# A change to a kernel

A Trainium2 kernel in raw Bass. Each change is traced through the code before it is run; then its result is given, and at the end why.

## The inputs

From the reference program:

~~~python
kernel_name = 'mk_seq_preln_d4_jaxref_r8_244b53'
~~~

The reference program's inputs, by name, type and shape:

~~~text
L0_attn_x: float32 [1, 2048, 128]
L0_attn_W_Q: float32 [16, 64, 128]
L0_attn_b_Q: float32 [16, 64]
L0_attn_W_K: float32 [16, 64, 128]
L0_attn_b_K: float32 [16, 64]
L0_attn_W_V: float32 [16, 64, 128]
L0_attn_b_V: float32 [16, 64]
L0_attn_W_O: float32 [16, 128, 64]
L0_attn_b_O: float32 [128]
L0_ffn_wg: float32 [128, 8]
L0_ffn_W: float32 [8, 128, 128]
L0_ffn_b: float32 [8, 128]
L1_attn_w_q: float32 [128, 1024]
L1_attn_w_k: float32 [128, 1024]
L1_attn_w_v: float32 [128, 1024]
L1_attn_w_u: float32 [1024, 128]
L1_attn_b_u: float32 [128]
L1_ffn_W_r: float32 [128, 128]
L1_ffn_W_k: float32 [128, 128]
L1_ffn_W_v: float32 [128, 128]
L1_ffn_mu_r: float32 [128]
L1_ffn_mu_k: float32 [128]
L2_attn_q_weight: float32 [128, 16, 8]
L2_attn_v_weight: float32 [128, 16, 8]
L2_attn_out_w: float32 [128, 128]
L2_attn_out_b: float32 [128]
L2_ffn_W1: float32 [512, 128]
L2_ffn_b1: float32 [512]
L2_ffn_W2: float32 [128, 512]
L2_ffn_b2: float32 [128]
L3_attn_ext_w1: float32 [5, 128, 64]
L3_attn_ext_b1: float32 [5, 64]
L3_attn_ext_w2: float32 [5, 64]
L3_attn_ext_b2: float32 [5]
L3_attn_qkv_w: float32 [128, 3072]
L3_attn_out_w: float32 [1024, 128]
L3_attn_out_b: float32 [128]
L3_attn_faw: float32 [16, 5]
L3_ffn_w1: float32 [512, 128]
L3_ffn_b1: float32 [512]
L3_ffn_w2: float32 [128, 512]
L3_ffn_b2: float32 [128]
~~~

## The kernel

This version passes the check below. Parts that the changes do not touch are left out, as marked.

~~~python
from contextlib import ExitStack
import numpy as np
import concourse.bass as bass
from concourse import mybir
F32 = mybir.dt.float32
F32R = mybir.dt.float32r
BF16 = mybir.dt.bfloat16
ALU = mybir.AluOpType
ACT = mybir.ActivationFunctionType
AX = mybir.AxisListType
P = 128
T = 2048
D = 128
# ... lines 14 to 16 left out
TPC = CH // P
# ... lines 18 to 22 left out
FF = 512
NJ = FF // P
# ... lines 25 to 33 left out
SCA, SCB, MAXB, OUT, MISC = 0, 2, 4, 6, 7
SLOT_BANK = (MISC, SCB, SCB + 1)
RING = 8
def at_least(engine, sem, value):
    if not (isinstance(value, int) and value <= 0):
        engine.wait_ge(sem, value)
def head(h2):
    return slice(h2 * DH, (h2 + 1) * DH)
class Layer:
    def __init__(self, n, causal, scale, biased, featured):
        self.n, self.causal, self.scale = n, causal, scale
        self.biased, self.featured = biased, featured
        self.loads = 2 if biased else 1
        self.rows = 4 if featured else 0
# ... lines 48 to 56 left out
        self.sums = []
        for k, (c, two) in enumerate(self.steps):
            (_, qa, _), (_, qb, _) = two
            if k == self.first[c]:
                self.sums.append([("pair", qb)] + ([("copy", qb)] if qb else []))
            else:
                self.sums.append([("one", 0, qa), ("one", 1, qb)])
        self.sums_to = [0]
        for ops in self.sums:
            self.sums_to.append(self.sums_to[-1] + len(ops))
        self.NS = self.sums_to[-1]
        self.base = 0 if causal else 1
        self.units = []
        if featured:
            self.units.append([("tile0",)])
        room, seg = 0, None
        for t in range(NT):
            blocks = (t + 2) // 2 if causal else NT // 2
            b = 0
            while b < blocks:
                if room == 0:
                    self.units.append([])
                    room = TPC
                n_ = min(room, blocks - b)
                self.units[-1].append(("seg", t, (TPC - room) * P, b, n_, b == 0, b + n_ == blocks))
# ... lines 82 to 85 left out
        self.U = len(self.units)
        self.relus_to, self.tops_to = [0], [0]
        for u in self.units:
            plain = u[0][0] == "tile0"
            self.relus_to.append(self.relus_to[-1] + (0 if plain else 1))
            self.tops_to.append(self.tops_to[-1] + (1 if plain else 2 * len(u)))
        self.NR, self.NTOP = self.relus_to[-1], self.tops_to[-1]
        self.cuts_to = [0]
        for u in self.units:
# ... lines 95 to 97 left out
        full = [u for u in range(self.U) if self.units[u][0][0] != "tile0"]
        self.unit_at = {u: last_at - (len(full) - 1 - n_) for n_, u in enumerate(full)}
        if featured:
# ... lines 101 to 115 left out
        self.jobs = [(g - self.G, sl, kind, c) for (g, sl), (kind, c) in zip(qk_at, self.qk)]
        self.jobs += [(g - self.G, sl, "V", c) for c, (g, sl) in enumerate(v_at)]
        self.jobs += [(g, sl, "mt", c) for c, (g, sl) in enumerate(mt_at)]
        self.jobs += [(g, sl, "den", c) for c, (g, sl) in enumerate(den_at)]
        self.jobs += [(g, sl, "op", c) for c, (g, sl) in enumerate(op_at)]
        early = [u for u in range(self.U) if self.unit_at[u] < 0]
        mts = [c for c, (g, _) in enumerate(mt_at) if g < 0]
        self.opening, units = [], list(early)
        ahead = 2 if causal else 5
        others = self.qk[ahead:] + [("V", c) for c in range(NC)]
        for kind, c in self.qk[:ahead]:
            self.opening.append(("job", kind, c))
        if featured:
            self.opening.append(("unit", units.pop(0)))
        while units or others or mts:
            while mts and (not units or units[0] >= self.chunk_units(mts[0])):
                self.opening.append(("job", "mt", mts.pop(0)))
            ready = not others or all(self.qk_needed(g[1]) <= 8 - sum(o[0] != "V" for o in others)
                                      for u in units[:1] for g in self.units[u])
            if units and ready:
                self.opening.append(("unit", units.pop(0)))
            if others:
                self.opening.append(("job", *others.pop(0)))
        self.n_open = len(early)
        self.mul_at = [(g + 2, c) for c, (g, _) in enumerate(den_at)]
        self.inv_at = [(g + 1, c) for c, (g, _) in enumerate(den_at)]
        self.out_at = [(k // 2, c) for c, k in enumerate(self.end)]
        self.X = self.G * PAIRS + 1
        self.stat_at = [(g + 1, c) for c, (g, _) in enumerate(op_at) if c < NC - 1]
        self.norm_at = [(max(self.G, g + 2), c) for c, (g, _) in enumerate(op_at) if c < NC - 1]
    def main(self, x):
        return x < self.G * PAIRS
    def units_in(self, x):
        if not 0 <= x < self.G * PAIRS:
            return []
# ... lines 151 to 157 stand in the diff
            return []
        return sorted((sl, kind, n, c) for g, sl, kind, c in self.jobs for n in range(PAIRS)
                      if g + self.G * n == x and not (kind in ("den", "op") and self.closing(n, c)))
    def closing(self, n, c):
        return n == PAIRS - 1 and c == NC - 1
    def norms_in(self, table, x):
        g = x - self.G * (PAIRS - 1)
        return [c for at, c in table if at == g or (g > self.G and at > self.G)]
    def due(self, table, x):
        return [(n, c) for g, c in table for n in range(PAIRS)
                if g + self.G * n == x and not (table is not self.out_at and self.closing(n, c))]
    def opening_items(self):
        jobs, units = 0, 0
        for item in self.opening:
            if item[0] == "job":
                yield (*item, jobs % 4)
                jobs += 1
            else:
                yield (*item, None, MAXB + 2 * (units % 2))
                units += 1
    def qk_index(self, kind, c):
        return self.qk.index((kind, c))
    def qk_needed(self, t):
        last = t // TPC if self.causal else NC - 1
        return max([self.qk_index("Q", t // TPC)] + [self.qk_index("K", c) for c in range(last + 1)]) + 1
    def chunk_units(self, c):
        return max(u for u, segs in enumerate(self.units) for g in segs
# ... lines 185 to 195 left out
def program(nc, a, out):
    with ExitStack() as ctx:
        def sb(name, shape, dt=F32):
# ... lines 199 to 233 left out
        before = sb("before", [P, P])
# ... lines 235 to 242 left out
        wexp = sb("wexp", [P, E_EXP, D])
# ... lines 244 to 274 left out
        ps = ctx.enter_context(nc.psum_tensor("ps", [P, 8, CH], F32))
        def bank(b):
            return ps[:, b, :]
        def excess_of(slot):
            return over2 if slot else over
# ... lines 280 to 292 left out
        A = [{k: sem(f"{k}_{L.n}") for k in (
# ... lines 294 to 300 left out
            "md_ready",
            "relu_ready",
            "mb_ready",
            "top_ready",
# ... lines 305 to 309 left out
            "p_ready",
# ... lines 311 to 323 left out
        A[2]["bias_in"] = sem("bias_in")
# ... lines 325 to 341 left out
        F = [{k: sem(f"{k}_{n}") for k in ("h_psum", "h_ready", "f_psum", "f_used")} for n in range(2)]
# ... lines 343 to 365 left out
        def _(sp):
# ... lines 367 to 371 left out
            def attention(L):
# ... lines 373 to 381 left out
                def load_bias(h, p):
                    for h2 in range(2):
                        sp.dma_start(bT[p][h2 * TPC:(h2 + 1) * TPC, :, :],
                                     brow_dram[bass.ds(2 * h + h2, 1), :].rearrange("o (c r q) -> (o r) c q", c=NC, r=TPC))\
                            .then_inc(s["bias_in"], 16)
                        sp.dma_start(auxQ[p][h2 * DH + ROW_B:h2 * DH + ROW_B + 2, :],
                                     bparts_dram[bass.ds(2 * h + h2, 1), :, :].rearrange("o m t -> (o m) t"))\
                            .then_inc(s["bias_in"], 16)
                def max_rows(h, c, p):
                    sp.wait_ge(s["mt_ready"], NC * h + c + 1)
                    at_least(sp, s["mrow_done"], 64 * (NC * h + c))
# ... lines 393 to 408 left out
                def cycle(x):
# ... lines 410 to 418 left out
                    if L.main(x) and g == 1 and n + 1 < PAIRS and L.featured:
                        at_least(sp, s["st_ready"], 2 * K * n)
                        load_bias(n + 1, 1 - n % 2)
                    if L.main(x) and g == 5 and n + 1 < PAIRS:
                        at_least(sp, s["op_ready"], NC * n)
                        load_out(n + 1, 1 - n % 2)
                    for _, kind, m, c in L.jobs_in(x):
                        if kind == "mt":
# ... lines 427 to 429 left out
                def opening():
                    load_pair(0, 0)
                    load_out(0, 0)
                    if L.featured:
# ... lines 434 to 437 left out
                    for what, kind, c, b in L.opening_items():
                        if what == "job" and kind == "mt":
# ... lines 440 to 464 left out
        def _(pe):
# ... lines 466 to 473 left out
            def attention(L):
                s = A[L.n]
                K, U = L.K, L.U
                def mm(o, w, m, start, stop):
                    return pe.matmul(o, w, m, start=start, stop=stop, skip_group_check=True)
                def released(kind, h, c):
# ... lines 480 to 483 left out
                    elif kind == "mt":
# ... lines 485 to 489 left out
                def job(kind, h, c, p, b=MISC):
# ... lines 491 to 506 left out
                    elif kind == "mt":
                        pe.wait_ge(s["top_ready"], L.NTOP * h + L.tops_to[L.chunk_units(c)])
# ... lines 509 to 523 left out
                def scores(n, p, k, two):
                    c, tiles = L.steps[k]
                    j, q0, diag = tiles[two]
                    keys = slice(j * P, (j + 1) * P)
                    queries = slice(c * CH + q0, (c + 1) * CH)
                    for m, (kk, qq) in enumerate(((Kh, Qh), (Kh, Ql), (Kl, Qh))):
                        for h2 in range(2):
                            mm(ps[:, 2 * two + h2, q0:CH], kk[p][head(h2), keys], qq[p][head(h2), queries], m == 0, False)
                    for h2 in range(2):
                        ins = mm(ps[:, 2 * two + h2, q0:CH], auxK[head(h2), keys], auxQ[p][head(h2), queries], False, True)
                    ins.then_inc(s["st_ready"], 1)
                def tile0(h, p, b0=MAXB):
                    pe.wait_ge(s["hi_ready"], 8 * h + L.qk_needed(0))
                    at_least(pe, s["top_ready"], L.NTOP * h)
                    for h2 in range(2):
                        mm(ps[:, b0 + h2, 0:P], Qh[p][head(h2), 0:P], Kh[p][head(h2), 0:P], True, False)
                    for h2 in range(2):
                        ins = mm(ps[:, b0 + h2, 0:P], auxQ[p][head(h2), 0:P], mk0[head(h2), :], False, True)
                    ins.then_inc(s["mb_ready"], 1)
                def excess(h, p, u, b0):
                    for _, t, col, b, nb, _, ends in L.units[u]:
                        pe.wait_ge(s["hi_ready"], 8 * h + L.qk_needed(t))
                        pe.wait_ge(s["kd_ready"], NC * h + L.k_needed(t))
                        w = nb * P
                        masked = L.featured and b == 0
                        for h2 in range(2):
                            ins = mm(ps[:, b0 + h2, col:col + w], Qh[p][head(h2), t * P:(t + 1) * P],
                                     Kd[p][head(h2), b * P:b * P + w], True, not masked)
                        if masked:
                            for h2 in range(2):
                                ins = mm(ps[:, b0 + h2, col:col + P], auxQ[p][head(h2), t * P:(t + 1) * P],
# ... lines 555 to 561 stand in the diff
                        for h2 in range(2):
                            ins = mm(ps[:, b0 + h2, col:col + nb * P], Qh[p][head(h2), t * P:(t + 1) * P],
                                     tiles[head(h2), b:b + nb, L.base, :], True, not masked)
                        if masked:
                            for h2 in range(2):
                                ins = mm(ps[:, b0 + h2, col:col + nb * P], selq[head(h2), :], negb[head(h2), 0:nb * P], False, True)
                    ins.then_inc(s["mb_ready"], 1)
                def values(n, p, k):
                    c, tiles = L.steps[k]
                    if k == L.first[c]:
                        at_least(pe, s["o_ready"], NC * n + c)
                    pe.wait_ge(s["p_ready"], 2 * K * n + 2 * k + 2)
                    if tiles[1][2]:
                        pe.wait_ge(s["diag_cut"], NT * n + tiles[1][0] + 1)
                    for two, (j, q0, _) in enumerate(tiles):
                        e = 2 * ((2 * k + two) % RING)
                        for h2 in range(2):
                            ins = mm(ps[head(h2), OUT, q0:CH], V[p][:, j, head(h2)], work[:, e + h2, q0:CH],
                                     k == L.first[c] and two == 0, k + 1 == L.end[c] and two == 1)
                    ins.then_inc(s["pv_done"], 1)
                def row_block(x):
# ... lines 583 to 593 stand in the diff
                            pe.wait_ge(s["bias_in"], 64 * n + 64)
# ... lines 595 to 603 stand in the diff
                        if job_at[b] is not None:
# ... lines 605 to 631 stand in the diff
                            if sl == slot:
                                b = SLOT_BANK[sl]
                                if sl and L.main(x):
                                    pe.wait_ge(s["p_ready"], 4 * x + 4)
                                if job_at[b] is not None:
                                    released(*job_at[b])
                                job(kind, m, c, m % 2, b)
                                job_at[b] = (kind, m, c)
                    jobs(0)
                    for half in range(2):
                        if 0 < x <= L.G * PAIRS:
                            n, g = (x - 1) // L.G, (x - 1) % L.G
                            values(n, n % 2, 2 * g + half)
                        jobs(1 + half)
                def opening():
# ... lines 647 to 652 stand in the diff
                            if kind != "mt":
                                pe.wait_ge(yt_ready, NC * LN_OF[L.n] + c + 1)
                            if job_at[b] is not None:
                                released(*job_at[b])
                            job(kind, 0, c, 0, b)
                            job_at[b] = (kind, 0, c)
                        elif L.units[kind][0][0] == "tile0":
                            pe.wait_ge(s["bias_in"], 64)
                            tile0(0, 0, b)
                        else:
# ... lines 663 to 671 stand in the diff
                    n, c = PAIRS - 1, NC - 1
                    if job_at[MISC] is not None:
                        released(*job_at[MISC])
                    pe.wait_ge(s["acc_ready"], L.NS * PAIRS)
                    for t in range(TPC):
                        for h2 in range(2):
                            ins = mm(ps[:, MISC, 2 * t + h2:2 * t + h2 + 1], acc[:, c % 2, h2, t * P:(t + 1) * P], ones[:, 0:1],
                                     True, True)
                    ins.then_inc(s["den_psum"], 1)
                    pe.wait_ge(s["p_ready"], 2 * K * PAIRS)
                    pe.wait_ge(s["o_ready"], NC * PAIRS)
                    for t in range(TPC):
                        for h2 in range(2):
                            ins = mm(ps[:, SCA + h2, t * P:(t + 1) * P], oT[head(h2), c % 2, t * P:(t + 1) * P],
                                     wo[n % 2][head(h2), :], True, True)
                    ins.then_inc(s["op_ready"], 1)
                    for chunk in range(NC):
                        norm(NEXT_LN[L.n], chunk)
                job_at = [None] * 8
                opening()
# ... lines 692 to 697 left out
            def experts():
# ... lines 699 to 708 left out
                for c in range(NC):
                    at_least(pe, cT_ready, c - 1)
# ... lines 711 to 759 left out
            def l2_weight(m):
                at_least(pe, l2_ready, m)
# ... lines 762 to 847 left out
        def _(act):
# ... lines 849 to 861 left out
            def attention(L):
                s = A[L.n]
                K, U = L.K, L.U
                def copy_out(h, c):
                    act.wait_ge(s["pv_done"], K * h + L.end[c])
                    at_least(act, s["on_ready"], NC * h + c - 1)
                    act.activation(oT[:, c % 2, :], bank(OUT), ACT.Copy).then_inc(s["o_ready"], 1)
                def sums(h, c, b):
                    act.wait_ge(s["den_psum"], NC * h + c + 1)
                    at_least(act, s["comp_in"], 32 * (NC * h + c))
                    at_least(act, s["on_ready"], NC * h + c)
                    act.activation(den[:], bank(b), ACT.Copy).then_inc(s["den_ready"], 1)
                def job(kind, h, c, p, b=MISC):
                    if kind in ("Q", "K"):
                        act.wait_ge(s["proj_ready"], 8 * h + L.qk_index(kind, c) + 1)
                        dst, w = (Qh, 0) if kind == "Q" else (Kh, 1)
                        act.activation(dst[p][:, c * CH:(c + 1) * CH], bank(b), ACT.Identity,
                                       bias=bqk[:, p, w:w + 1]).then_inc(s["hi_ready"], 1)
                    elif kind == "V":
                        act.wait_ge(s["v_psum"], NC * h + c + 1)
                        act.activation(V[p][:, c * TPC:(c + 1) * TPC, :].rearrange("p t d -> p (t d)"), bank(b),
                                       ACT.Copy).then_inc(s["v_ready"], 1)
                    elif kind == "den":
                        sums(h, c, b)
                def cycle(x):
                    n, g = x // L.G, x % L.G
                    def jobs(slot):
                        for sl, kind, m, c in L.jobs_in(x):
                            if sl == slot:
# ... lines 891 to 896 stand in the diff
                            q0 = L.steps[2 * g + j // 2][1][j % 2][1]
                            e = tile % RING
                            act.wait_ge(s["st_ready"], tile + 1)
                            if tile >= RING:
                                m, k = (tile - RING) // (2 * K), (tile - RING) % (2 * K) // 2
                                act.wait_ge(s["acc_ready"], L.NS * m + L.sums_to[k + 1])
                                act.wait_ge(s["pv_done"], (tile - RING) // 2 + 1)
# ... lines 904 to 918 stand in the diff
                def opening():
                    for what, kind, c, b in L.opening_items():
                        if what == "job":
                            job(kind, 0, c, 0, b)
                        elif L.units[kind][0][0] != "tile0":
                            w = L.units[kind][-1][2] + L.units[kind][-1][4] * P
                            act.wait_ge(s["md_ready"], L.relus_to[kind] + 1)
                            act.activation(excess_of(int(b != MAXB))[:, :, 0:w], ps[:, b:b + 2, 0:w], ACT.Relu)\
                                .then_inc(s["relu_ready"], 1)
                opening()
                for at in range(L.X):
                    cycle(at)
                k = NEXT_LN[L.n]
                for c in L.norms_in(L.norm_at, L.X):
                    deviations(k, c)
                norm(k, 0)
                norm(k, 1)
                deviations(k, 3)
                norm(k, 2)
# ... lines 938 to 949 left out
            for c in range(NC):
# ... lines 951 to 953 left out
                act.activation(work[:, 12 + c, :], bank(2 + c % 2), ACT.Relu).then_inc(kr_ready, 1)
# ... lines 955 to 961 left out
            hidden(0, ACT.Relu)
# ... lines 963 to 982 left out
        def _(pool):
# ... lines 984 to 996 left out
            def attention(L):
# ... lines 998 to 1000 left out
                def differences(h, c):
                    p = h % 2
                    pool.wait_ge(s["hi_ready"], 8 * h + L.qk_index("K", c) + 1)
                    tiles = Kh[p][:].bitcast(F32).rearrange("p (n two k) -> p n two k", two=2, k=P)
                    pool.tensor_tensor(Kd[p][:, c * (CH // 2):(c + 1) * (CH // 2)].rearrange("p (n k) -> p n k", k=P),
                                       tiles[:, 2 * c:2 * c + 2, 1 - L.base, :], tiles[:, 2 * c:2 * c + 2, L.base, :],
                                       ALU.subtract).then_inc(s["kd_ready"], 1)
                def normalise(h, c):
                    pool.wait_ge(s["rden_in"], 32 * (NC * h + c + 1))
                    pool.wait_ge(s["o_ready"], NC * h + c + 1)
                    at_least(pool, s["op_ready"], NC * h + c)
                    pool.tensor_tensor(oN[:], oT[:, c % 2, :], rden[:], ALU.mult).then_inc(s["on_ready"], 1)
                def cut_unit(h, u, slot):
                    if L.cuts_to[u + 1] > L.cuts_to[u]:
                        pool.wait_ge(s["relu_ready"], L.NR * h + L.relus_to[u] + 1)
                        for _, t, col, b, nb, _, ends in L.units[u]:
                            if ends:
                                o = excess_of(slot)[:, :, col + (nb - 1) * P:col + nb * P]
                                last_alone = t % 2 == 0
                                pool.affine_select(o, none if last_alone else o, [[0, 2], [-1, P]], ALU.is_ge,
# ... lines 1021 to 1026 stand in the diff
                        for j in range(4):
                            tile = 4 * x + j
                            _, q0, diag = L.steps[2 * (x % L.G) + j // 2][1][j % 2]
                            if diag:
                                e = tile % RING
                                o = work[:, 2 * e:2 * e + 2, q0:q0 + P]
# ... lines 1033 to 1040 stand in the diff
                for what, u, c, b in L.opening_items():
                    if what == "unit":
                        cut_unit(0, u, int(b != MAXB))
                    elif u == "K":
                        differences(0, c)
                biased(OBIAS_OF[L.n], LN_OF[L.n])
                for at in range(L.X):
                    cycle(at)
            def biased(n, k):
                for c in range(NC):
                    pool.wait_ge(yn_ready, k * NT + (c + 1) * TPC)
                    xs = x[:, c * TPC:(c + 1) * TPC, :]
                    pool.tensor_tensor(xs, xs, obias[:, n:n + 1, :].to_broadcast([P, TPC, D]), ALU.add).then_inc(xb_ready, 1)
            zero, low = pool.to_reg(0.0), pool.to_reg(-BIG)
            pool.wait_ge(weights_ready, 1)
            attention(LAYERS[0])
            attention(LAYERS[1])
            biased(2, 4)
            biased(3, 5)
            attention(LAYERS[2])
            biased(5, 7)
        @block.vector
        def _(dve):
# ... lines 1064 to 1068 left out
            def variances(c):
                tiles = range(c * TPC, (c + 1) * TPC)
                ts = slice(c * TPC, (c + 1) * TPC)
                for t in tiles:
                    ins = dve.bn_stats(stats[:, t, :], x[:, t, :])
                link(ins)
                for t in tiles:
                    ins = dve.bn_aggr(mv[:, t, :], stats[:, t, :])
                link(ins)
                dve.tensor_scalar(stats[:, ts, 0], mv[:, ts, 1], EPS, None, ALU.add).then_inc(var_ready, 1)
# ... lines 1079 to 1085 left out
            def attention(L):
                s = A[L.n]
                K, U = L.K, L.U
                def job(kind, h, c, p, b=MISC):
                    cols = slice(c * CH, (c + 1) * CH)
                    if kind in ("Q", "K"):
                        dve.wait_ge(s["hi_ready"], 8 * h + L.qk_index(kind, c) + 1)
                        hi, lo, w = (Qh[p], Ql[p], 0) if kind == "Q" else (Kh[p], Kl[p], 1)
                        dve.scalar_tensor_tensor(lo[:, cols], bank(b), bqk[:, p, w:w + 1], hi[:, cols].bitcast(F32),
                                                 ALU.add, ALU.subtract).then_inc(s["lo_ready"], 1)
                    elif kind == "mt":
                        top = ps[0:2 * TPC, b, 0:P]
                        dve.wait_ge(s["mt_psum"], NC * h + c + 1)
                        if L.featured:
                            dve.wait_ge(s["bias_in"], 64 * h + 64)
# ... lines 1101 to 1105 left out
                        at_least(dve, s["mrow_done"], 64 * (NC * h + c - 1))
# ... lines 1107 to 1109 left out
                    elif kind == "op":
# ... lines 1111 to 1114 left out
                        dve.tensor_tensor(xs, xs, bank(b).rearrange("p (t d) -> p t d", d=D), ALU.add)\
# ... lines 1116 to 1119 left out
                def sums_of(x):
                    n, g = x // L.G, x % L.G
                    return [(n, k, m) for k in (2 * g, 2 * g + 1) for m in range(len(L.sums[k]))]
                def add(n, k, m):
                    c, tiles = L.steps[k]
                    slots = [2 * ((2 * K * n + 2 * k + two) % RING) for two in range(2)]
                    op = L.sums[k][m]
                    if op[0] == "pair":
                        q0 = op[1]
                        at_least(dve, s["den_psum"], NC * n + c - 1)
                        dve.wait_ge(s["p_ready"], 2 * K * n + 2 * k + 2)
                        if tiles[1][2]:
                            dve.wait_ge(s["diag_cut"], NT * n + tiles[1][0] + 1)
                        dve.tensor_tensor(acc[:, c % 2, :, q0:CH], work[:, slots[0]:slots[0] + 2, q0:CH],
                                          work[:, slots[1]:slots[1] + 2, q0:CH], ALU.add).then_inc(s["acc_ready"], 1)
                    elif op[0] == "copy":
                        dve.tensor_copy(acc[:, c % 2, :, 0:op[1]], work[:, slots[0]:slots[0] + 2, 0:op[1]])\
                            .then_inc(s["acc_ready"], 1)
                    else:
                        _, two, q0 = op
                        o = acc[:, c % 2, :, q0:CH]
                        dve.wait_ge(s["p_ready"], 2 * K * n + 2 * k + two + 1)
                        if tiles[two][2]:
                            dve.wait_ge(s["diag_cut"], NT * n + tiles[two][0] + 1)
                        dve.wait_ge(s["acc_ready"], L.NS * n + L.sums_to[k] + m)
                        dve.tensor_tensor(o, o, work[:, slots[two]:slots[two] + 2, q0:CH], ALU.add).then_inc(s["acc_ready"], 1)
                def tops(h, u, b0=MAXB, slot=0):
                    based = U * h + u + 1
                    clipped = excess_of(slot)
                    if L.units[u][0][0] == "tile0":
                        dve.wait_ge(s["mb_ready"], based)
                        dve.tensor_reduce(mpart[:, 0, :, 0], ps[:, b0:b0 + 2, 0:P], AX.X, ALU.max).then_inc(s["top_ready"], 1)
                        return
                    at_least(dve, s["top_ready"], L.NTOP * h + L.tops_to[u])
                    dve.wait_ge(s["mb_ready"], based)
                    if L.cuts_to[u + 1] > L.cuts_to[u]:
                        dve.wait_ge(s["unit_cut"], L.NCUT * h + L.cuts_to[u + 1])
                    for _, t, col, b, nb, begins, ends in L.units[u]:
                        w = nb * P
                        for h2 in range(2):
                            start = LOWEST if begins else mpart[:, 1, h2, t:t + 1]
                            if L.featured and t == 0 and begins:
                                start = mpart[:, 0, h2, t:t + 1]
                            to = h2 * TPC + t % TPC
                            dst = mcol[:, t // TPC, to:to + 1] if ends else mpart[:, 1, h2, t:t + 1]
# ... lines 1165 to 1193 stand in the diff
                    for c in L.norms_in(L.stat_at, x):
                        next_variances(c)
                    for c in L.norms_in(L.norm_at, x):
                        next_norm(c)
                def opening():
                    for what, kind, c, b in L.opening_items():
                        if what == "job":
                            job(kind, 0, c, 0, b)
                        else:
                            tops(0, kind, b, int(b != MAXB))
                def next_variances(c):
                    dve.wait_ge(s["x_added"], NC * (PAIRS - 1) + c + 1)
                    variances(c)
                def next_norm(c):
                    dve.wait_ge(s["pv_done"], K * (PAIRS - 1))
                    norm(NEXT_LN[L.n], c)
                def closing():
                    for c in L.norms_in(L.stat_at, L.X):
                        next_variances(c)
                    for c in L.norms_in(L.norm_at, L.X):
# ... lines 1214 to 1219 left out
                    for h2 in range(2):
                        for t in range(TPC):
                            xs = x[:, c * TPC + t, :]
                            ins = dve.scalar_tensor_tensor(xs, ps[:, SCA + h2, t * P:(t + 1) * P], rcol[:, 2 * t + h2:2 * t + h2 + 1],
                                                           xs, ALU.mult, ALU.add)
# ... lines 1225 to 1233 left out
            def abs_sum(o, w):
                return dve.tensor_reduce(o, w, AX.X, ALU.add, apply_absolute_value=True)
            def weights():
# ... lines 1237 to 1240 left out
                for m in range(2):
# ... lines 1242 to 1254 left out
                    dve.tensor_tensor(work[:, 4 + m, :], w, work[:, 7, :], ALU.add).then_inc(wm_ready, 1)
                    dve.wait_ge(wm_ready, m + 1)
                dve.wait_ge(gam_psum, 1)
                link(dve.tensor_scalar(gam[:, 2:4], ps[:, 0, 0:2], 1.0 / (FF * D), EPS, ALU.mult, ALU.add))
# ... lines 1259 to 1272 left out
                link(dve.tensor_tensor(obias[:, 0, :], obias[:, 0, :], ps[:, 7, 0:D], ALU.add))
            def experts():
# ... lines 1275 to 1284 left out
                link(dve.tensor_reduce(fw[1], sm[2], AX.X, ALU.add))
# ... lines 1286 to 1297 left out
                for k in (1, 2, 4, 8):
                    link(dve.tensor_tensor(sm[dst][:, k:NT, :], sm[src][:, k:NT, :], sm[src][:, 0:NT - k, :], ALU.add))
# ... lines 1300 to 1302 left out
                link(dve.tensor_tensor(sm[1], sm[0], ps[:, 1, 0:P].rearrange("p (t e) -> p t e", e=E_EXP), ALU.add))
# ... lines 1304 to 1307 left out
                for t in range(NT):
# ... lines 1309 to 1314 left out
                    link(dve.tensor_tensor(x[:, t, :], x[:, t, :], ps[:, 5 if t % 2 == 0 else 2, 0:D], ALU.add))
                    for e in range(E_EXP):
                        dve.scalar_tensor_tensor(x[:, t, :], ps[:, b0 + e // 4, (e % 4) * D:(e % 4 + 1) * D],
                                                 sm[5][:, t, e:e + 1], x[:, t, :], ALU.mult, ALU.add).then_inc(x_exp, 1)
# ... lines 1319 to 1321 left out
            def channel_mix():
                for c in range(NC):
# ... lines 1324 to 1326 left out
                    for m in range(2):
                        link(dve.tensor_scalar(mixed[:], cur, mu[:, m:m + 1], None, ALU.mult))
                        t1 = mixed[:]
                        dve.scalar_tensor_tensor(work[:, 4 * m + c, :], prev, mu[:, 2 + m:3 + m], t1,
                                                 ALU.mult, ALU.add).then_inc(mix_ready, 1)
# ... lines 1332 to 1339 left out
            def mixed_in(c):
# ... lines 1341 to 1344 left out
                link(dve.tensor_tensor(xs, xs, work[:, 12 + c, :].rearrange("p (t d) -> p t d", d=D), ALU.add))
# ... lines 1346 to 1357 left out
            def add_out(ready, b0, n, done=None, after=None):
                for c in range(NC):
# ... lines 1360 to 1362 left out
                    ins = dve.tensor_tensor(xs, xs, bank(b0 + c).rearrange("p (t d) -> p t d", d=D), ALU.add)
                    if done is not None:
# ... lines 1365 to 1367 left out
                    if after is not None:
# ... lines 1369 to 1371 left out
                if after is not None:
                    norm(after, NC - 1)
            def features():
# ... lines 1375 to 1377 left out
                link(dve.tensor_reduce(faw[:, 6:7], faw[:, 0:NF], AX.X, ALU.add))
# ... lines 1379 to 1383 left out
                for c in range(NC):
                    dve.wait_ge(br_ready, c + 1)
                    at_least(dve, br_out, 32 * c)
# ... lines 1387 to 1411 left out
            dve.tensor_scalar(mu[:, 2:4], mu[:, 0:2], -1.0, 1.0, ALU.mult, ALU.add)
# ... lines 1413 to 1451 left out
def laid_out(i):
# ... lines 1453 to 1469 left out
    tiles = lambda w: w.reshape(NJ, P, D).transpose(1, 0, 2).reshape(P, FF)
    d["mlp_w"] = np.stack([i["L2_ffn_W1"].T, tiles(i["L2_ffn_W2"].T), tiles(i["L3_ffn_w1"]), i["L3_ffn_w2"]], 1)
# ... lines 1472 to 1493 left out
~~~

## The check

Each version is built for the chip and then run in the instruction-level simulator with its race detector on. The run must end, and the outputs must be finite and agree with the reference within bounds. A version can fail by a data race, a semaphore race, a deadlock, NaN or inf, wrong values, a read of memory that it has not written, or a refusal by the build. The simulator fills memory that was never written with NaN and refuses most reads of bytes that still belong to an earlier tile.

## Change 1, to the kernel above

~~~diff
--- before.py
+++ after.py
@@ -151,7 +151,7 @@
         return sorted((k % 2, n, u) for u, k in self.unit_at.items() for n in range(PAIRS)
                       if k // 2 + self.G * n == x and self.units[u][0][0] != "tile0")
     def tile0_in(self, x):
-        found = [m for sl, m, u in self.units_in(x - 1) if self.featured and u == 1]
+        found = [m for sl, m, u in self.units_in(x) if self.featured and u == 1]
         return found[0] if found else None
     def jobs_in(self, x):
         if x < 0:
@@ -555,7 +555,6 @@
                                          mk0[head(h2), :], False, True)
                     ins.then_inc(s["md_ready"], 1)
                 def base(h, p, u, b0=MAXB):
-                    pe.wait_ge(s["relu_ready"], L.NR * h + L.relus_to[u] + 1)
                     for _, t, col, b, nb, _, ends in L.units[u]:
                         masked = L.featured and t == 0
                         tiles = Kh[p][:].rearrange("p (b two k) -> p b two k", two=2, k=P)
@@ -583,11 +582,12 @@
                     n, g = x // L.G, x % L.G
                     p = n % 2
                     tiles = 4 * x
-                    pending = {sl: (m, u) for sl, m, u in L.units_in(x - 1)}
+                    units = {sl: (m, u) for sl, m, u in L.units_in(x)}
                     c = L.steps[2 * g][0]
-                    if 0 in pending:
-                        m, u = pending[0]
-                        base(m, m % 2, u)
+                    if 0 in units:
+                        m, u = units[0]
+                        at_least(pe, s["top_ready"], L.NTOP * m + L.tops_to[u])
+                        excess(m, m % 2, u, MAXB)
                     if g == 0:
                         pe.wait_ge(s["lo_ready"], 8 * n + 8)
                         if L.featured:
@@ -595,9 +595,9 @@
                     if 2 * g == L.first[c]:
                         pe.wait_ge(s["mrow_done"], 64 * (NC * n + c + 1))
                     at_least(pe, s["p_ready"], tiles - 1)
-                    if 1 in pending:
-                        m, u = pending[1]
-                        pe.wait_ge(s["relu_ready"], L.NR * m + L.relus_to[u] + 1)
+                    for sl, m, u in L.units_in(x - 1):
+                        if sl:
+                            pe.wait_ge(s["relu_ready"], L.NR * m + L.relus_to[u] + 1)
                     scores(n, p, 2 * g, 0)
                     at_least(pe, s["p_ready"], tiles)
                     for b in SLOT_BANK[1:]:
@@ -605,27 +605,28 @@
                             released(*job_at[b])
                             job_at[b] = None
                     scores(n, p, 2 * g, 1)
-                    m0 = L.tile0_in(x)
-                    if m0 is not None:
-                        pe.wait_ge(s["bias_in"], 64 * m0 + 64)
-                        tile0(m0, m0 % 2)
-                        pe.wait_ge(s["p_ready"], tiles + 1)
-                        scores(n, p, 2 * g + 1, 0)
-                    if 1 in pending:
-                        m, u = pending[1]
-                        at_least(pe, s["top_ready"], L.NTOP * m + L.tops_to[u])
+                    if 0 in units:
+                        m, u = units[0]
+                        pe.wait_ge(s["relu_ready"], L.NR * m + L.relus_to[u] + 1)
                         base(m, m % 2, u)
-                    if m0 is None:
-                        pe.wait_ge(s["p_ready"], tiles + 1)
-                        scores(n, p, 2 * g + 1, 0)
+                    pe.wait_ge(s["p_ready"], tiles + 1)
+                    scores(n, p, 2 * g + 1, 0)
                     pe.wait_ge(s["p_ready"], tiles + 2)
                     scores(n, p, 2 * g + 1, 1)
-                    units = L.units_in(x)
-                    for sl, m, u in units:
-                        if sl:
-                            pe.wait_ge(s["p_ready"], tiles + 3)
-                        at_least(pe, s["top_ready"], L.NTOP * units[0][1] + L.tops_to[units[0][2]])
-                        excess(m, m % 2, u, SCA if sl else MAXB)
+                    if 1 in units:
+                        m, u = units[1]
+                        m0 = L.tile0_in(x)
+                        if m0 is not None:
+                            pe.wait_ge(s["bias_in"], 64 * m0 + 64)
+                            tile0(m0, m0 % 2)
+                        else:
+                            at_least(pe, s["top_ready"], L.NTOP * m + L.tops_to[u])
+                            base(m, m % 2, u)
+                        pe.wait_ge(s["p_ready"], tiles + 3)
+                        excess(m, m % 2, u, SCA)
+                        if m0 is not None:
+                            pe.wait_ge(s["top_ready"], L.NTOP * m + L.tops_to[u])
+                            base(m, m % 2, u)
                 def column_block(x):
                     def jobs(slot):
                         for sl, kind, m, c in L.jobs_in(x):
@@ -647,6 +648,7 @@
                     based = None
                     for what, kind, c, b in L.opening_items():
                         if kind == "mt" and based is not None:
+                            pe.wait_ge(s["relu_ready"], L.relus_to[based[0]] + 1)
                             base(0, 0, *based)
                             based = None
                         if what == "job":
@@ -663,9 +665,11 @@
                             at_least(pe, s["top_ready"], L.tops_to[max(kind - 1, 0)])
                             excess(0, 0, kind, b)
                         if based is not None:
+                            pe.wait_ge(s["relu_ready"], L.relus_to[based[0]] + 1)
                             base(0, 0, *based)
                         based = (kind, b) if what == "unit" and L.units[kind][0][0] != "tile0" else None
                     if based is not None:
+                        pe.wait_ge(s["relu_ready"], L.relus_to[based[0]] + 1)
                         base(0, 0, *based)
                     pe.wait_ge(s["v_ready"], NC)
                 def closing():
@@ -891,6 +895,15 @@
                                 job(kind, m, c, m % 2, SLOT_BANK[sl])
                     for c in L.norms_in(L.norm_at, x):
                         deviations(NEXT_LN[L.n], c)
+                    def clip(slot):
+                        for sl, m, u in L.units_in(x):
+                            if sl == slot:
+                                w = L.units[u][-1][2] + L.units[u][-1][4] * P
+                                b = SCA if sl else MAXB
+                                act.wait_ge(s["md_ready"], L.NR * m + L.relus_to[u] + 1)
+                                act.activation(excess_of(sl)[:, :, 0:w], ps[:, b:b + 2, 0:w], ACT.Relu)\
+                                    .then_inc(s["relu_ready"], 1)
+                    clip(0)
                     if L.main(x):
                         for j in range(4):
                             tile = 4 * x + j
@@ -904,15 +917,9 @@
                             b = SCB if j % 2 else SCA
                             act.activation(work[:, 2 * e:2 * e + 2, q0:CH], ps[:, b:b + 2, q0:CH], ACT.Exp,
                                            scale=L.scale).then_inc(s["p_ready"], 1)
-                    for slot in range(2):
-                        for sl, m, u in L.units_in(x):
-                            if sl == slot:
-                                w = L.units[u][-1][2] + L.units[u][-1][4] * P
-                                b = SCA if sl else MAXB
-                                act.wait_ge(s["md_ready"], L.NR * m + L.relus_to[u] + 1)
-                                act.activation(excess_of(sl)[:, :, 0:w], ps[:, b:b + 2, 0:w], ACT.Relu)\
-                                    .then_inc(s["relu_ready"], 1)
-                        jobs(slot)
+                    clip(1)
+                    jobs(0)
+                    jobs(1)
                     for m, c in L.due(L.out_at, x):
                         copy_out(m, c)
                     jobs(2)
@@ -1021,6 +1028,10 @@
                                                    low if last_alone else zero, base=0, channel_multiplier=1)\
                                     .then_inc(s["unit_cut"], 1)
                 def cycle(x):
+                    units = L.units_in(x)
+                    for sl, m, u in units:
+                        if sl == 0:
+                            cut_unit(m, u, sl)
                     for m, c in L.due(L.mul_at, x):
                         normalise(m, c)
                     if L.main(x) and L.causal:
@@ -1033,8 +1044,9 @@
                                 pool.wait_ge(s["p_ready"], tile + 1)
                                 pool.affine_select(o, o, [[0, 2], [1, P]], ALU.is_ge, zero, base=0, channel_multiplier=-1)\
                                     .then_inc(s["diag_cut"], 1)
-                    for sl, m, u in L.units_in(x):
-                        cut_unit(m, u, sl)
+                    for sl, m, u in units:
+                        if sl:
+                            cut_unit(m, u, sl)
                     for sl, kind, m, c in L.jobs_in(x):
                         if kind == "K":
                             differences(m, c)
@@ -1165,29 +1177,35 @@
                             dve.tensor_tensor_reduce(clipped[:, h2, col:col + w], ps[:, b0 + h2, col:col + w], clipped[:, h2, col:col + w],
                                                      1.0, start, ALU.add, ALU.max, dst).then_inc(s["top_ready"], 1)
                 def cycle(x):
-                    before_ = L.units_in(x - 1)
+                    units = L.units_in(x)
                     sums = sums_of(x) if L.main(x) else []
                     last = sums_of(x - 1)[-1:] if 0 < x and L.main(x - 1) else []
                     def jobs(slot):
                         for sl, kind, m, c in L.jobs_in(x):
                             if sl == slot:
                                 job(kind, m, c, m % 2, SLOT_BANK[sl])
-                    for sl, m, u in before_:
+                    rows_of_maxima = any(sl == 0 and kind == "mt" for sl, kind, _, _ in L.jobs_in(x))
+                    for which in last:
+                        add(*which)
+                    for sl, m, u in units:
                         if sl == 0:
                             tops(m, u)
-                    for which in last:
-                        add(*which)
-                    if L.tile0_in(x) is not None:
-                        tops(L.tile0_in(x), 0)
-                    for sl, m, u in before_:
-                        if sl == 1:
-                            tops(m, u, slot=1)
                     for m, c in L.due(L.inv_at, x):
                         inverse(m, c)
                     for which in sums[:1]:
                         add(*which)
-                    jobs(0)
-                    for which in sums[1:-1]:
+                    if rows_of_maxima:
+                        jobs(0)
+                    if L.tile0_in(x) is not None:
+                        tops(L.tile0_in(x), 0)
+                    for which in sums[1:2]:
+                        add(*which)
+                    for sl, m, u in units:
+                        if sl == 1:
+                            tops(m, u, slot=1)
+                    if not rows_of_maxima:
+                        jobs(0)
+                    for which in sums[2:-1]:
                         add(*which)
                     jobs(1)
                     jobs(2)
~~~

### Trace

1. Hunks in order.
 - `tile0_in` looks at `units_in(x)` instead of `x - 1`.
 - `base` loses its `relu_ready` wait.
 - PE `row_block`: slot 0 `excess` goes to MAXB (banks 4, 5) at the block start and slot 0 `base` after `scores(2g, 1)`. Slot 1 `base` or `tile0` goes to MAXB after the last scores, then `excess` to SCA (banks 0, 1).
 - PE `opening`: three explicit `relu_ready` waits.
 - ACT: `clip(0)` before the exps, `clip(1)` after, then jobs 0 and 1.
 - Pool: slot 0 cut first, slot 1 cut last.
 - DVE: tops of block x run in cycle x, interleaved with the sums, with `jobs(0)` early or late.

2. Sizes. T=2048, so NT is 16 with TPC=4, NC=4. Non-causal: each chunk has 16 key tiles, 8 steps, so K=32 and G=16. It has 16*8=128 blocks, 32 full units, one for each of the 2G=32 slots. Causal: steps 2+4+6+8=20, G=10, and 72 blocks make 20 units in 20 slots.

3. MAXB in a middle block with both slots. `excess` 0 waits for `top_ready` at `NTOP*m + tops_to[u]`, so all earlier tops have read the bank. ACT reads it after `md_ready`. `base(m, m % 2, u)` stands behind `relu_ready ... + 1`. DVE reads after `mb_ready` at U*h+u+1. Slot 1 `base` waits for `tops_to[u]` of its own unit, which includes slot 0's tops. The next block's `excess` 0 waits for slot 1's tops. Every change of engine on banks 4 and 5 has a wait.

4. SCA. `excess` slot 1 waits for p_ready tiles+3, which is the exp of tile 4x+2, the last SCA reader. `clip(1)` follows all four exps and md_ready. The next `scores(n, p, 2 * g, 0)` waits for relu_ready of the slot 1 units of x-1. Closed by that loop.

5. The removed wait. Slot 1 `base` now precedes its own `excess`, where the `hi_ready` wait is, and `base` itself waits for nothing. Can it read Qh or Kh before ACT writes them? The old excess in `row_block(x)` needed these chunks already. If `row_block(x)` precedes `column_block(x)` (the loop is left out), the jobs belong to x-1 or earlier. ACT runs the jobs of x-1 before the exps of x. PE passed `p_ready` tiles+2 before this base. The Trainium skill's PSUM page calls ScalarE's queue strict FIFO, and the increment is attached to the finishing activation. So the exp's increment follows the write of Qh/Kh. The DVE route helps too: its Q/K job waits for hi_ready before later tops. No gap here.

6. The `over`/`over2` buffers. `clip(0)` in x overwrites what tops of x-1 read; its md_ready comes from an excess that waited for those tops. `clip(1)` follows a base that waited for all earlier tops, or a tile0 that waited for `NTOP * h`. Pool's cut waits for relu_ready, and DVE waits for `unit_cut`. Slots and increments stay in order 0, 1.

7. In `row_block`, `tile0` sits only under `if 1 in units`. Could u==1 fall in slot 0? In the old code slot 0's tops came before tile0's and would have waited for top_ready NTOP*h+1, which only tile0's tops raise, with DVE stuck before them. The passing version therefore has u==1 in slot 1. New order: tile0 (mb_ready U*h+1), excess, wait for top_ready NTOP*m+1, base (U*h+2). DVE runs `tops(…, 0)` before the slot 1 tops. Counts agree.

8. Bias for tile0. SP loads pair n+1's at g==1. The wait `bias_in` 64*m0+64 remains, now before the excess that reads auxQ, which orders that read better than before.

9. Can `rows_of_maxima` deadlock with tile0? If an mt job and tile0 shared a block, DVE would wait for mt_psum from `column_block`, while PE waited in `row_block` for tile0's tops. Which layer is featured? The aux term is added positively to Kd at b==0 and also to tile 0's scores. Kd is tile(1-base) minus tile(base), so tile 0 carries plus only with base 1, the non-causal layer. There u==1 follows the last unit of the previous head directly, in one block B. The mt of chunk 3 needs that last unit; under the old order its tops ran in B+1, so mt is at B+1 or later. Chunk 2's last unit is 8 slots earlier, block B-4, so its mt can be at B-3. A coincidence would need that mt to slip by three blocks. `mt_at` is left out, so this stays a small risk.

10. Ordinary mt blocks. DVE does last, tops 0, the first sum, then mt. PE's row needs tops 0 and ACT's exps. The exps need `acc_ready` of tiles of x-2, whose last sum is at the start of DVE cycle x-1. PE's slot 1 base and excess need nothing DVE does after mt. No cycle.

11. The split sums: `[:1]`, `[1:2]`, `[2:-1]`, last in the next cycle. A two-element list would add the last twice. A block has two steps; first steps are even (0, 2, 6, 12 causal; multiples of 8 otherwise), giving one pair, maybe a copy, and two "one" entries: 3 or 4. Other blocks have 4. With 3 the third slice is empty and the last remains; with 4 nothing repeats.

12. Pool's slot 0 cut now precedes `normalise`. It needs only `clip(0)`, which ACT runs before the exps. Could ACT be stuck in x-1 on `on_ready`? In `sums`, only if a den job came one block after the previous chunk's. Chunks end at blocks 1, 3, 6, 10 in the causal layer, so natural spacing within a head is at least two; `den_at` is left out. ACT's `deviations` before `clip(0)` occurs only at `norm_at` >= G of the last pair, where `units_in` is empty.

13. WAR on `mcol`: tops of the next head write a chunk's columns a block sooner, but several blocks after the mt transpose, whose mt_psum DVE has waited for. The opening keeps each base behind its relu wait. The new ACT, Pool and DVE calls reuse the old operands, so legality is unchanged.

14. Weighing: no certain fault. The riskiest new access is slot 1 `base` reading Qh/Kh without hi_ready, closed by `pe.wait_ge(s["p_ready"], tiles + 2)` behind ACT's ordered jobs. The remaining doubt is a deadlock through the unseen job placement. The forecast is a pass.

Verdict before the run: it passes the check (chance of passing: 82 in 100).

### Result

The version failed with a data race.

~~~text
RaceCondition: Single-core race (core 0)
WRITE(wexp) without proper synchronization with prior op WRITE(wexp) which is DVE instruction #159, but this WRITE is only synchronized with DVE instructions through #156.
Prior Instruction I-37603 : DVE TENSOR_TENSOR_REDUCE_ADD_MAX wait:S[mb_ready_0]>=13 out=[dt.float32@wexp_set:[[1024, 128], [1, 512]], dt.float32@mpart_set+38:[[64, 128], [1, 1]]] in=[dt.float32@ps_set+2048:[[4096, 128], [1, 512]], dt.float32@wexp_set:[[1024, 128], [1, 512]], -300000000000000000000000000000000000000, 1] isa_opcode=174 verify=True op_name=TENSOR_TENSOR_REDUCE_ADD_MAX rd1_en=True subdim=0 shape=CustomDveShape.TTSS imm2=0.0 row=1 perf_max=0 stateful=False 
Current Instruction I-28159 : ACT Activation wait:S[md_ready_0]>=13 out=[dt.float32@wexp_set:[[1024, 128], [1, 1024]]] in=[dt.float32@ps_set:[[4096, 128], [1, 1024]], 0, 1, 0] func=ActivationFunctionType.Relu  update:S[relu_ready_0]++1
~~~

## Trying a fix

Both instructions serve unit 12 of head 0. The current one is the ACT Relu of `clip(1)`, `md_ready_0` >= 13, from SCA into `wexp`. The prior one, DVE #159, is the reduction in `tops`, `mb_ready_0` >= 13, reading MAXB (`ps_set+2048`) and rewriting `wexp`; `mpart_set+38` is t = 6. The Relu should come first. Before the change `base` waited for `relu_ready`, so `mb_ready` implied a finished clip. Now PE issues the slot 1 `base` before its `excess`, and the wait in `base` is gone. `tops` waits for `unit_cut` only when the unit has a cut; an uncut slot 1 unit has nothing after the clip to wait for. DVE needs `relu_ready` there. A wait in PE's slot 1 `base` would block the `excess` that feeds the clip.

~~~diff
--- before.py
+++ after.py
@@ -1167,4 +1167,6 @@
                     if L.cuts_to[u + 1] > L.cuts_to[u]:
                         dve.wait_ge(s["unit_cut"], L.NCUT * h + L.cuts_to[u + 1])
+                    else:
+                        dve.wait_ge(s["relu_ready"], L.NR * h + L.relus_to[u] + 1)
                     for _, t, col, b, nb, begins, ends in L.units[u]:
                         w = nb * P
~~~

Every uncut unit now waits on DVE for its own Relu; cut units already reach it through Pool's `relu_ready` wait and `unit_cut`. The count is the one PE and Pool use, and ACT alone raises it in order. The clip needs the exps and the `excess`, and their sums were finished by the start of DVE's previous cycle, so no circular wait appears. A second fault from the left-out job placement, hidden by this early race, remains the main risk. Chance of passing: 85 in 100.

The patched version passed the check.

The pass confirms the added wait as a cure; nothing was run on a chip. It keeps the new order and covers the `tile0` branch, which no message showed. Three statements need limits. "Now PE issues the slot 1 `base` before its `excess`" and "would block the `excess`" hold only without `tile0`: with it, `excess` comes before `base`. "Every uncut unit" leaves out the `tile0` unit, which returns early and has no Relu. That unit 12 has no cut is likely: the `cuts_to` lines are left out.

## Why change 1 failed

A semaphore orders only what comes before its increment. `mb_ready` says that the base product is in PSUM; it covers the clipped excess only if PE has waited for the Relu first. The deleted first line of `base` did that for each full unit, cut or not, and so protected the in-place use of `clipped` in `tops`.

On a chip (not run), the Trainium skill's overview says engines run in parallel unless a semaphore orders them. DVE could therefore reduce stale data, which is real harm.

The trace in hindsight. Step 6 went wrong: "Pool's cut waits for relu_ready, and DVE waits for `unit_cut`". It treated that wait as unconditional, while the printed line is guarded by `if L.cuts_to[u + 1] > L.cuts_to[u]:`. It also checked `clip(1)` only against earlier units' tops, never against the tops of its own unit.

Step 3 accepted "DVE reads after `mb_ready`" for the banks, and step 5 asked of the deleted wait only whether it protected Qh and Kh. Step 7 wrote down the order tile0, excess, `base` with only a `top_ready` wait, and did not notice that there too `mb_ready` can rise before the Relu is finished.

Following `clipped` in `tops` back to `clip(1)` would have shown no `relu_ready` wait on DVE, and none on PE for that unit before slot 1's base. Step 14 therefore named the wrong riskiest access.

To carry over. When a wait is removed from an engine that sits between a producer and a consumer, list every buffer the consumer reads on the strength of the later semaphore. Recheck each one for the branch in which a conditional wait is skipped.
